# A change to a kernel

A Trainium2 kernel in raw Bass. Each change is traced through the code before it is run; then its result is given, and at the end why.

## The inputs

From the reference program:

~~~python
kernel_name = 'mk_xattn_ffn_d4_seqx_r8_a664a6'
~~~

The reference program's inputs, by name, type and shape:

~~~text
x: float32 [8, 128, 128]
ctx_1024: float32 [8, 128, 128]
mask_Bx1xSxS2_bk0: bool [8, 1, 128, 128]
L0_xattn_Wq: float32 [128, 128]
L0_xattn_Wk: float32 [128, 128]
L0_xattn_Wv: float32 [128, 128]
L0_xattn_Wo: float32 [128, 128]
L0_ffn_Ws: float32 [128, 8]
L0_ffn_bs: float32 [8]
L0_ffn_W1: float32 [8, 128, 512]
L0_ffn_b1: float32 [8, 512]
L0_ffn_W2: float32 [8, 512, 128]
L0_ffn_b2: float32 [8, 128]
L1_xattn_W_q: float32 [128, 128]
L1_xattn_W_k: float32 [128, 128]
L1_xattn_W_v: float32 [128, 128]
L1_xattn_W_proj: float32 [128, 128]
L1_xattn_b_proj: float32 [128]
L1_ffn_w_gate: float32 [384, 128]
L1_ffn_w_up: float32 [384, 128]
L1_ffn_w_down: float32 [128, 384]
L2_xattn_Wq: float32 [128, 128]
L2_xattn_bq: float32 [128]
L2_xattn_Wkv: float32 [128, 256]
L2_xattn_bkv: float32 [256]
L2_xattn_Wo: float32 [128, 128]
L2_xattn_bo: float32 [128]
L2_ffn_centroids: float32 [8, 128]
L2_ffn_ln_g: float32 [8, 128]
L2_ffn_ln_b: float32 [8, 128]
L2_ffn_W1: float32 [8, 128, 512]
L2_ffn_b1: float32 [8, 512]
L2_ffn_W2: float32 [8, 512, 128]
L2_ffn_b2: float32 [8, 128]
L3_xattn_Wq: float32 [16, 128, 8]
L3_xattn_bq: float32 [16, 8]
L3_xattn_Wk: float32 [16, 128, 8]
L3_xattn_bk: float32 [16, 8]
L3_xattn_Wv: float32 [16, 128, 8]
L3_xattn_bv: float32 [16, 8]
L3_xattn_Wo: float32 [128, 128]
L3_xattn_bo: float32 [128]
L3_ffn_routers: float32 [4, 128, 16]
L3_ffn_W1: float32 [16, 128, 512]
L3_ffn_W2: float32 [16, 512, 128]
~~~

## The kernel

This version passes the check below. Parts that the changes do not touch are left out, as marked.

~~~python
import concourse.bass as bass
from concourse import mybir
from contextlib import ExitStack
F32 = mybir.dt.float32
BF16 = mybir.dt.bfloat16
I32 = mybir.dt.int32
U32 = mybir.dt.uint32
U8 = mybir.dt.uint8
ALU = mybir.AluOpType
ACT = mybir.ActivationFunctionType
AX = mybir.AxisListType
P = 128
B = 8
D = 128
# ... lines 15 to 19 left out
F = 512
FC = F // P
QF = 384
QC = QF // P
# ... lines 24 to 32 left out
ORDER = [g for n in range(GS) for g in (n, GS + 2 * n, GS + 2 * n + 1)]
# ... lines 34 to 40 left out
BITS = [26, 22, 18, 14, 10, 6, 2, 0]
# ... lines 42 to 65 left out
        self.before, self.par = before, par
# ... lines 67 to 77 left out
EARLY = 3
TIE = -(2.0 ** -25)
NEARLY = 1.0 - 2.0 ** -11
def build(nc, a, out):
    ctx = ExitStack()
    with ctx:
# ... lines 84 to 86 left out
        def S(name):
            if name not in sems:
                sems[name] = ctx.enter_context(nc.semaphore(name))
            return sems[name]
# ... lines 91 to 93 left out
        xn = sb("xn", [P, B, D])
# ... lines 95 to 103 left out
        scr = sb("scr", [P, 3 * QC * B * P])
# ... lines 105 to 129 left out
        ident = sb("ident", [P, P])
# ... lines 131 to 141 left out
        mv = sb("mv", [P, B, 2])
        rstds = sb("rstds", [P, 2, B])
        rstd, s2 = rstds[:, 0, :], rstds[:, 1, :]
        m2 = sb("m2", [P, B])
# ... lines 146 to 148 left out
        wqr = big[:, 2 * E8 * F + 1280:2 * E8 * F + 2432].rearrange("p (n k) -> p n k", n=3)
# ... lines 150 to 171 left out
        before = sb("before", [P, E16 + 1])
# ... lines 173 to 204 left out
        kv = sb("kv", [P, len(BITS)], I32)
# ... lines 206 to 253 left out
        wqT = sb("wqT", [P, 3, QF])
        wqTf = wqT[:, :, :].rearrange("p n k -> p (n k)")
# ... lines 256 to 263 left out
        QG, QU, QV = (scr[:, QC * B * P * n:QC * B * P * (n + 1)].rearrange("p (c t) -> p c t", c=QC) for n in range(3))
        QGi, QUi, QVi = (t.bitcast(I32) for t in (QG, QU, QV))
        PAIRS = [slice(2 * c, 2 * c + 2) for c in range(QC)]
        GU = [(0, 0, 0), (1, 2, 0), (2, 4, 0), (0, 1, 1), (1, 3, 1), (2, 5, 1)]
        magic, unmagic = wrc[:, 0:1], wrc[:, 1:2]
        psum = ctx.enter_context(nc.psum_tensor("psum", [P, 8, 512], F32))
        bank = [psum[:, n, :] for n in range(8)]
# ... lines 271 to 286 left out
        def pool_rstd(pool, link, n, i):
            t = slice(PARTS[n][i].start, PARTS[n][i].stop)
            pool.wait_ge(S("var_ready"), part(n, i))
            if n == XL[1]:
                link(pool, pool.tensor_tensor(rstd[:, t], mv[:, t, 1], eps1[:, t], ALU.add))
            else:
                link(pool, pool.tensor_scalar(rstd[:, t], mv[:, t, 1], EPS, None, ALU.add))
            pool.tensor_tensor(rstd[:, t], rstd[:, t], half[:, t], ALU.pow).then_inc(S("rstd_ready"), 1)
        def pool_two_norms(pool, link, n, i):
            t = slice(PARTS[n][i].start, PARTS[n][i].stop)
            pool.wait_ge(S("var_ready"), part(n, i))
            pool.tensor_scalar(rstd[:, t], mv[:, t, 1], EPS, None, ALU.add)
            link(pool, pool.tensor_scalar(s2[:, t], mv[:, t, 1], 1.0 + EPS, EPS * EPS, ALU.mult, ALU.add))
            pool.tensor_tensor(rstds[:, :, t], rstds[:, :, t],
                               half[:, t].unsqueeze(1).to_broadcast([P, 2, t.stop - t.start]), ALU.pow
                               ).then_inc(S("rstd_ready"), 1)
            pool.wait_ge(S("rstd_ready"), part(n, i))
            pool_shift(pool, link, s2, t)
        def pool_shift(pool, link, by, t):
            link(pool, pool.tensor_tensor(m2[:, t], mv[:, t, 0], by[:, t], ALU.mult))
            pool.tensor_scalar(m2[:, t], m2[:, t], -1.0, None, ALU.mult).then_inc(S("norm2_ready"), 1)
# ... lines 308 to 321 left out
        def act_xT(act, L, k):
            t = XT_PARTS[k]
            act.wait_ge(S("xT_ps"), 5 * CHOICE[L] + k + 2)
            act.activation(xnT[:, P * t.start:P * t.stop], bank[XT_BANK[k]][:, 0:P * len(t)], ACT.Copy
                           ).then_inc(S("xT_copied"), 1)
        def act_attention(act, L):
            n0 = B * L
            def copy_queries(which):
                for n in which:
                    h, c = n // 2, n % 2
                    act.wait_ge(S("q_ps"), 4 * L + n + 1)
                    act.activation(QT[:, c, 4 * h:4 * h + 4, :].rearrange("p b k -> p (b k)"), bank[4 + n],
                                   ACT.Identity, bias=bcol[:, L, c:c + 1]).then_inc(S("q_copied"), 1)
            def exp(i, c):
# ... lines 336 to 338 left out
                act.activation(PT[i % 2][:, c, :], pair(WU), ACT.Exp, scale=SCALE
                               ).then_inc(S(f"exp{c}"), 1)
            def copy_oU(i):
# ... lines 342 to 344 left out
                act.activation(oU[:, :], bank[6], ACT.Copy).then_inc(S("oU_copied"), 1)
            def copy_oT(i):
                act.wait_ge(S("oT_ps"), n0 + i + 1)
                act.activation(oT[:, :], outs(i)[:, 0:P], ACT.Copy).then_inc(S("oT_copied"), 1)
            if L != 2:
                act_keys(act, L, 4)
            for n in range(2):
                act.wait_ge(S("xnT_ps"), 2 * XT[L] + n + 1)
                act.activation(xnT[:, 512 * n:512 * n + 512], bank[6 * n], ACT.Copy).then_inc(S("xnT_copied"), 1)
# ... lines 354 to 373 left out
        def part_variance(dve, link, n, i, last):
            link(dve, last)
            for b in PARTS[n][i]:
                last = dve.bn_aggr(mv[:, b, :], stats[:, b, :])
            last.then_inc(S("var_ready"), 1)
        def normalise_tiles(dve, n, i, src, dst, tiles):
            dve.wait_ge(S("rstd_ready"), part(n, i))
            for b in tiles:
                dve.tensor_scalar(dst[:, b, :], src[:, b, :], mv[:, b, 0:1], rstd[:, b:b + 1],
                                  ALU.subtract, ALU.mult).then_inc(S("xn_ready"), 1)
        def sum_and_normalise(dve, link, n, add):
# ... lines 385 to 387 left out
            for i, tiles in enumerate(HALVES):
                normalise_tiles(dve, n, i, x, xn, tiles)
# ... lines 390 to 403 left out
        def dve_attention(dve, link, L):
# ... lines 405 to 438 left out
            n = XL[L] + 1
# ... lines 440 to 452 left out
            for i in range(B + 2):
# ... lines 454 to 465 left out
                if i == B + 1:
                    normalise_tiles(dve, n, 0, x, xn, range(0, EARLY if L in CHOICE else 6))
# ... lines 468 to 485 left out
            if L not in CHOICE:
                normalise_tiles(dve, n, 1, x, xn, PARTS[n][1])
        def normalise_rest(dve, L):
            n = XL[L] + 1
            if L < 3:
                normalise_tiles(dve, n, 0, x, xn, range(EARLY, 6))
            normalise_tiles(dve, n, 1, x, xn, PARTS[n][1])
        def unread(pe, b, n):
            for _ in range(n):
                pe.matmul(bank[b], identb[:, :], spareb, start=True, stop=True)
# ... lines 496 to 498 left out
        def pe_xnT(pe, ready, n):
            for b in range(B):
                if b == ENDED[0].stop:
                    unread(pe, 5, 5)
                pe.wait_ge(S(ready), n + b + 1)
                ins = pe.transpose(bank[b // 4][:, P * (b % 4):P * (b % 4) + P], xn[:, b, :], ident[:, :])
# ... lines 505 to 517 left out
        def act_keys(act, L, first):
            for n in range(4):
                h, c = n // 2, n % 2
                act.wait_ge(S("k_ps"), 4 * L + n + 1)
                act.activation(KT[:, c, 4 * h:4 * h + 4, :].rearrange("p b k -> p (b k)"), bank[first + n],
                               ACT.Identity, bias=bcol[:, 4 + L, c:c + 1]).then_inc(S("k_copied"), 1)
        def pe_attention(pe, L):
            n0 = B * L
            if L == 1:
# ... lines 527 to 529 left out
                pe.wait_ge(S("late_copied"), 1)
# ... lines 531 to 539 left out
            def phase(p):
                i, e = p // 2, p % 2
                j, d = (p - 3) // 2, (p - 3) % 2
                scoring, weighing = i < B, 0 <= j < B
                if scoring and i > 0:
                    pe.wait_ge(S(f"max{e}"), n0 + i)
                if weighing and d == 0:
                    pe.wait_ge(S("qa_ready"), n0 + j + 1)
                    if j > 0:
                        pe.wait_ge(S("exp1"), n0 + j)
                if weighing and d == 1:
                    pe.wait_ge(S("exp0"), n0 + j + 1)
                for c in range(2):
                    if scoring:
                        if i == 0:
                            pe.wait_ge(S("q_copied"), 4 * L + c + 1)
                        pe.wait_ge(S(f"km_ready{c}"), n0 + i + 1)
                        for r in range(2):
                            rows = slice(32 * (2 * r + e), 32 * (2 * r + e) + 32)
                            ins = pe.matmul(bank[2 * e + r][:, 2 * P * c:2 * P * c + 2 * P], QT[rows, c, i, :],
                                            Km[rows, i % KB, c, :, :].rearrange("p v k -> p (v k)"),
                                            start=c == 0, stop=L > 1, skip_group_check=True)
                        if c == 1 and L != 1:
                            ins.then_inc(S(f"scores{e}"), 1)
                    if weighing:
                        for v in range(2):
                            for r in range(2):
                                rows = slice(32 * (2 * r + d), 32 * (2 * r + d) + 32)
                                k = P * (2 * c + v)
                                ins = pe.matmul(bank[WU + r][:, k:k + P], Km[rows, j % KB, c, v, :], Qa[rows, c, :],
                                                start=c == 0 and v == 0, stop=L > 1, skip_group_check=True)
                        if c == 1 and L > 1:
                            ins.then_inc(S(f"weights_ps{d}"), 1)
                if weighing and L == 1:
                    for r in range(2):
                        ins = pe.matmul(bank[WU + r].rearrange("p (j q) -> p j q", j=4), fill[:, j, :],
                                        identb[:, :].unsqueeze(1).to_broadcast([P, 4, P]),
                                        start=False, stop=True, skip_group_check=True)
                    ins.then_inc(S(f"weights_ps{d}"), 1)
                if scoring and L == 1:
                    for r in range(2):
                        ins = pe.matmul(bank[2 * e + r].rearrange("p (j k) -> p j k", j=4), identb[:, :],
                                        fill[:, i, :].unsqueeze(1).to_broadcast([P, 4, P]),
                                        start=False, stop=True, skip_group_check=True)
                    ins.then_inc(S(f"scores{e}"), 1)
            def mask_weights(j, d):
                for r in range(2):
                    for v in range(HV):
                        k = P * (HV * r + v)
                        ins = pe.matmul(bank[WU + r][:, P * v:P * v + P], ind[:, j % 2, d, k:k + P], identb[:, :],
                                        start=False, stop=True, skip_group_check=True)
                ins.then_inc(S(f"weights_ps{d}"), 1)
# ... lines 592 to 597 left out
            def turn_maxima(i):
# ... lines 599 to 602 left out
                for c in range(2):
                    ins = pe.transpose(max_bank(i)[:, P * c:P * c + P], Mpf[:, P * c:P * c + P], ident[:, :])
# ... lines 605 to 616 left out
            def turn_outputs(i):
# ... lines 618 to 620 left out
                for g in range(4):
                    ins = pe.transpose(turned(i)[:, P * g:P * g + P], oU[:, P * g:P * g + P], ident[:, :])
                ins.then_inc(S("avs_ps"), 1)
            def out_transpose(i):
                pe.wait_ge(S("o_ready"), n0 + i + 1)
                pe.transpose(outs(i)[:, 0:P], o_sb[:, :], ident[:, :]).then_inc(S("oT_ps"), 1)
# ... lines 627 to 630 left out
            def turn(n):
                for b in HALVES[n]:
                    pe.wait_ge(S("xn_ready"), XR[L] + b + 1)
                    ins = pe.transpose(bank[6 * n][:, P * (b % 4):P * (b % 4) + P], xn[:, b, :], ident[:, :])
# ... lines 635 to 639 left out
            if L == 2:
                unread(pe, 5, 12)
# ... lines 642 to 645 left out
                if L == 1:
                    pe.wait_ge(S("x_combined"), 2)
                for n in range(2, 4):
                    project(wk, ctxT, n).then_inc(S("k_ps"), 1)
            if L == 3:
                pe.wait_ge(S("x_plus"), 1)
                unread(pe, 0, 14)
            turn(0)
            queries(0)
            queries(1)
            if L == 0:
                pe.wait_ge(S("k_copied"), 4 * L + 3)
                turn(1)
            phase(0)
            if L == 0:
                queries(2)
            pe.wait_ge(S("v_copied"), L + 1)
            phase(1)
            if L > 0:
                pe.wait_ge(S("k_copied"), 4 * L + 3)
                turn(1)
            if L == 0:
                queries(3)
                pe.wait_ge(S("q_copied"), 4 * L + 4)
                pe.wait_ge(S("consts"), 1)
                for c in range(2):
                    mask_zeros(0, c)
            phase(2)
            turn_maxima(0)
            def batch_with_zeros(i):
                phase(2 * i + 3)
                if i + 1 < B:
                    mask_zeros(i + 1, 0)
                mask_weights(i, 0)
                if i > 0:
                    attend(i - 1, 0)
                    attend(i - 1, 1)
                if i > 1:
# ... lines 684 to 693 stand in the diff
                    attend(i, 0)
                if i > 0:
                    turn_outputs(i - 1)
            def batch(i):
                phase(2 * i + 3)
                if i == 0:
                    queries(2)
                    queries(3)
                if i == B - 1 and L == 1:
                    unread(pe, 0, 4)
                if i > 0:
                    attend(i - 1, 0)
                    attend(i - 1, 1)
                if i > 1:
                    out_transpose(i - 2)
                phase(2 * i + 4)
                if i == 0:
                    pe.wait_ge(S("q_copied"), 4 * L + 4)
                if i > 1:
                    out_project(i - 2)
                if i + 1 < B:
                    turn_maxima(i + 1)
                if i == 0:
                    unread(pe, 7, 2)
                if i == B - 1:
                    if L == 1:
                        unread(pe, 0, 2)
                    attend(i, 0)
                if i > 0:
                    turn_outputs(i - 1)
            for i in range(B):
                if L == 0:
                    batch_with_zeros(i)
                else:
                    batch(i)
            def turn_x(k):
                t = XT_PARTS[k]
                pe.wait_ge(S("x_res"), n0 + t.stop)
                for b in t:
                    ins = pe.transpose(bank[XT_BANK[k]][:, P * (b - t.start):P * (b - t.start) + P], x[:, b, :], ident[:, :])
                ins.then_inc(S("xT_ps"), 1)
            def sum_router():
                pe.wait_ge(S("consts"), 3)
                pe.wait_ge(*{0: (S("ld_b0"), 64), 2: (S("late_copied"), 2), 3: (S("ld_rw16"), 16)}[L])
# ... lines 738 to 756 left out
            else:
                unread(pe, 0, 2)
            turn_outputs(B - 1)
            out_project(B - 2)
            if L in CHOICE:
                turn_x(1)
                unread(pe, 6, 2)
            else:
                unread(pe, 0, 4)
# ... lines 766 to 768 left out
            else:
                unread(pe, 0, 2)
# ... lines 771 to 777 left out
            else:
                unread(pe, 0, 3)
# ... lines 780 to 784 left out
        def pe_blocks(pe, m, pick):
            n0 = m.before
            w1, w2 = W1[m.layer], W2[m.layer]
            def tokens(j, p):
# ... lines 789 to 791 left out
                pe.transpose(bank[0][:, 0:P], xs[:, p, :], ident[:, :]).then_inc(S("xsT_ps"), 1)
# ... lines 793 to 797 left out
            def transposes(j):
# ... lines 799 to 801 left out
                for c in range(FC):
                    ins = pe.transpose(bank[2][:, P * c:P * c + P], hs[:, P * c:P * c + P], ident[:, :])
# ... lines 804 to 844 left out
        def dve_blocks(dve, link, m, hots, chosen):
# ... lines 846 to 856 left out
            def hidden(j):
                e = expert(dve, m, j)
                dve.wait_ge(S("h_ps"), n0 + j + 1)
                bias = b1r[:, bass.ds(e, 1), :].rearrange("p a f -> p (a f)")
                if due(n0 + j):
                    dve.wait_ge(S("h_ready"), n0 + j)
                dve.tensor_tensor(hb[:, :], bank[1], bias, ALU.add).then_inc(S("hb_ready"), 1)
            def outputs(j, p):
                e = expert(dve, m, j)
                bias = b2r[:, e, :]
# ... lines 867 to 872 left out
                dve.tensor_tensor(ys[:, p, :], bank[3][:, 0:D], bias, ALU.add).then_inc(S("y_ready"), 1)
# ... lines 874 to 890 left out
        def pe_prefix(pe, E, own_marked=False):
            pe.matmul(bank[5][:, 0:B * E], tri[:, :], ohb[:, 0:B * E], start=True, stop=False)
            if own_marked:
                pe.matmul(bank[5][:, 0:B * E], own[:, :], ohb[:, 0:B * E], start=False, stop=False)
            for b in range(B - 1):
                n = B - 1 - b
                pe.matmul(bank[5][:, E * b + E:B * E].rearrange("p (b e) -> p b e", b=n), onesb[:, :],
                          ohb[:, E * b:E * b + E].unsqueeze(1).to_broadcast([P, n, E]),
                          start=False, stop=b == B - 2)
            for b in range(B):
                ins = pe.matmul(bank[5][:, 256:256 + E], onesb[:, :], ohb[:, E * b:E * b + E],
                                start=b == 0, stop=b == B - 1)
            return ins
        def dve_softmax(dve, link, k, E, bias):
            v = lambda t: t[:, 0:B * E].rearrange("p (b e) -> p b e", b=B)
            dve.wait_ge(S("logits"), k.logits + 1)
            dve.wait_ge(S("rstd_ready"), part(XL[0] + 1, 1))
            link(dve, dve.tensor_tensor(v(lg), v(bank[4]), rstd[:, :].unsqueeze(2).to_broadcast([P, B, E]), ALU.mult))
            link(dve, dve.tensor_tensor(v(lg), v(lg), bias.unsqueeze(1).to_broadcast([P, B, E]), ALU.add))
            link(dve, dve.tensor_reduce(r1[:, 0:B].unsqueeze(2), v(lg), AX.X, ALU.max))
            dve.tensor_tensor(v(lg), v(lg), r1[:, 0:B].unsqueeze(2).to_broadcast([P, B, E]), ALU.subtract
                              ).then_inc(S("logits_shifted"), 1)
            dve.wait_ge(S("logits_exp"), k.exps + 1)
            link(dve, dve.tensor_reduce(r1[:, 0:B].unsqueeze(2), v(lt), AX.X, ALU.add))
            link(dve, dve.reciprocal(r1[:, 0:B], r1[:, 0:B]))
            for b in HALVES:
                t, n = slice(b.start, b.stop), len(b)
                r1w = r1[:, t].unsqueeze(2).to_broadcast([P, n, E]).unsqueeze(3).to_broadcast([P, n, E, ROWS])
                dve.tensor_tensor(probs[:, t], v(lt)[:, t].unsqueeze(3).to_broadcast([P, n, E, ROWS]), r1w, ALU.mult
                                  ).then_inc(S("probs"), 1)
        def act_softmax(act, k, E):
            act.wait_ge(S("logits_shifted"), k.exps + 1)
            act.activation(lt[:, 0:B * E], lg[:, 0:B * E], ACT.Exp).then_inc(S("logits_exp"), 1)
        def pe_choice(pe):
            pe_later_weights(pe)
            for b in range(B):
                pe.wait_ge(S("probs"), b // 4 + 1)
                ins = pe.transpose(bank[6 + b // 4][:, P * (b % 4):P * (b % 4) + P],
# ... lines 929 to 940 stand in the diff
                         ).then_inc(S("pick_ps"), 1)
            pe.wait_ge(S("pick_step"), 2)
            pe_prefix(pe, E16).then_inc(S("pick_ps"), 1)
            pe.wait_ge(S("tokens_numbered"), 3)
            def pick(e):
                pe.wait_ge(S("pick_step"), e + 3)
                if e > 1:
                    pe.wait_ge(S("indices"), e - 1)
                for b in range(B):
                    ins = pe.matmul(bank[5 - e % 2][:, 320 + 5 * e:325 + 5 * e], hot[:, e, b, :], tv[:, e, b, :],
                                    start=b == 0, stop=b == B - 1)
                ins.then_inc(S("pick_ps"), 1)
            for e in range(3):
                pick(e)
                if e > 0:
                    unread(pe, 3, 4 * e)
            pe.wait_ge(S("sums_clear"), 1)
            pe_blocks(pe, M0, pick)
        def dve_digits(dve, link):
            dve.wait_ge(S("rows_numbered"), 1)
            for r, bit in enumerate(BITS):
                dve.tensor_scalar(kv[:, r:r + 1], iotp[:, :], ROWS - 1 if r + 1 < len(BITS) else 3, bit,
                                  ALU.bitwise_and, ALU.logical_shift_left)
            link(dve, dve.memset(lowf[:, 0:1], 0.0))
            for r in range(WHOLE):
                last = dve.tensor_scalar(kvm[:, r:r + 1], kv[:, r + 1:r + 2], -2.0 ** BITS[r], None, ALU.add)
# ... lines 967 to 973 stand in the diff
            def test(r, limit):
                link(dve, dve.tensor_scalar(above, rows, limit.bitcast(F32), None, ALU.is_ge, ALU.add,
                                            accum_out=cnt[:, :]))
                dve.tensor_scalar(enough[:, :], cnt[:, :], CAP - 0.5, 0.25 if r + 1 == len(BITS) else 2.0 ** BITS[r],
                                  ALU.is_ge, ALU.mult).then_inc(S("enough"), 1)
            limit = kv[:, 0:1]
            for r in range(WHOLE):
                test(r, limit)
                if r > 0:
                    link(dve, dve.scalar_tensor_tensor(lowf[:, 0:1], digit(r - 1), -2.0 ** BITS[r - 1], lowf[:, 0:1], ALU.add, ALU.add))
                link(dve, dve.tensor_tensor(lowf[:, 1:2], lowf[:, 0:1], kvm[:, r:r + 1], ALU.add))
                dve.wait_ge(S("digit_ps"), r + 1)
                link(dve, dve.tensor_tensor(cand, digit(r), lowf[:, 1:2], ALU.add))
                limit = cand
            r = WHOLE
            test(r, cand)
            link(dve, dve.scalar_tensor_tensor(lowf[:, 0:1], digit(r - 1), -2.0 ** BITS[r - 1], lowf[:, 0:1], ALU.add, ALU.add))
            link(dve, dve.tensor_scalar(lowf[:, 1:2], lowf[:, 0:1], -2.0 ** BITS[r], None, ALU.add))
            dve.wait_ge(S("digit_ps"), r + 1)
            link(dve, dve.tensor_tensor(low, digit(r), lowf[:, 1:2], ALU.add))
            link(dve, dve.tensor_tensor(cand, low, kv[:, r + 1:r + 2], ALU.bitwise_or))
            for r in range(WHOLE + 1, len(BITS)):
                test(r, cand)
                if r + 1 < len(BITS):
                    link(dve, dve.tensor_tensor(base, low, kv[:, r + 1:r + 2], ALU.bitwise_or))
                dve.wait_ge(S("digit_ps"), r + 1)
                link(dve, dve.tensor_scalar(delta, digit(r), -2.0 ** BITS[r], None, ALU.add))
                if r + 1 < len(BITS):
                    link(dve, dve.tensor_tensor(cand, base, delta, ALU.bitwise_or))
                    link(dve, dve.tensor_tensor(low, low, delta, ALU.bitwise_or))
                else:
                    dve.tensor_tensor(low, low, delta, ALU.bitwise_or).then_inc(S("pick_step"), 1)
            dve.memset(psum[:, 6:8, :], 0.0).then_inc(S("sums_clear"), 1)
            over = ohb[:, 0:B * E16].rearrange("p (b g e) -> p b g e", b=B, g=2)
            dve.wait_ge(S("pick_ps"), 1)
            limits = bank[4][:, P:2 * P].rearrange("p (e k) -> p e k", e=E8)[:, :, 0].unsqueeze(1).to_broadcast([P, B, E8])
            dve.tensor_tensor(over[:, :, 0, :], prob1, limits, ALU.is_gt)
# ... lines 1011 to 1042 left out
            sum_and_normalise(dve, link, XL[1], add)
# ... lines 1044 to 1051 left out
            link(pool, pool.tensor_scalar(eps1[:, :], unmasked[:, :], -2.0 ** 20, EPS, ALU.mult, ALU.add))
            link(pool, pool.iota(toki, [[1, B * P]], 0, 0))
            pool.tensor_copy(tokf, toki).then_inc(S("tokens_numbered"), 1)
            pool.tensor_copy(same.rearrange("p (e k) -> p e k", e=HC), hmask[:, :].unsqueeze(2).to_broadcast([P, HC, ROWS])
                             ).then_inc(S("tokens_numbered"), 1)
            pool.tensor_scalar(tv[:, :, :, 0], blank[:, 0, 0:B].unsqueeze(1).to_broadcast([P, E8, B]), float(B * P), None,
                               ALU.subtract)
            pool.tensor_copy(tv[:, :, :, 1], row[:, 0:1].unsqueeze(2).to_broadcast([P, E8, B]))
            pool.wait_ge(S("probs"), 2)
            p = prob1.rearrange("p b e -> p e b")
            link(pool, pool.tensor_copy(tv[:, :, :, 2], p))
            link(pool, pool.tensor_tensor(prest, p, tv[:, :, :, 2], ALU.subtract))
            link(pool, pool.tensor_copy(tv[:, :, :, 3], prest))
            link(pool, pool.tensor_tensor(prest, prest, tv[:, :, :, 3], ALU.subtract))
            pool.tensor_copy(tv[:, :, :, 4], prest).then_inc(S("tokens_numbered"), 1)
            pool.wait_ge(S("xn_stored"), 16)
            for j in range(B):
                pool.wait_ge(S("indices"), j + 1)
                gather(j)
        def dve_quantised_weights(dve, link):
            v = wqr[:, :, :].rearrange("p n (k i) -> p (n k) i", i=32)
            wide = lambda t: t[:, :].unsqueeze(2).to_broadcast([P, 36, 32])
            flat = wqr[:, :, :].rearrange("p n k -> p (n k)")
            dve.wait_ge(S("ld_wqr"), 48)
            link(dve, dve.tensor_reduce(wsc[:, :].unsqueeze(2), v, AX.X, ALU.max, apply_absolute_value=True))
            link(dve, dve.tensor_scalar(wsc[:, :], wsc[:, :], 1.0 / WMAX, TINY, ALU.mult, ALU.max))
            link(dve, dve.reciprocal(wrc[:, :], wsc[:, :]))
            link(dve, dve.tensor_tensor(v, v, wide(wrc), ALU.mult))
            link(dve, dve.tensor_scalar(flat, flat, WMAX, -WMAX - 1.0, ALU.min, ALU.max))
            link(dve, dve.tensor_scalar(flat, flat, MAGIC, MAGIC, ALU.add, ALU.subtract))
            dve.tensor_tensor(v, v, wide(wsc), ALU.mult).then_inc(S("wq4"), 1)
        def pe_later_weights(pe):
            pe.wait_ge(S("ld_wt"), 80)
            for n in range(4):
                ins = pe.transpose(bank[2][:, P * n:P * n + P], wraw[:, 6 + n, :], ident[:, :])
            ins.then_inc(S("late_ps"), 1)
            pe.wait_ge(S("ld_e8w"), 48)
# ... lines 1089 to 1100 stand in the diff
                act.activation(dst, bank[2][:, P * n:P * n + P].rearrange("p (h d) -> p h d", h=H), ACT.Copy)
            act.activation(wv[:, 1, :], bank[2][:, 2 * P:3 * P], ACT.Copy)
            act.activation(wo[:, 1, :], bank[2][:, 3 * P:4 * P], ACT.Copy).then_inc(S("late_copied"), 1)
            act.wait_ge(S("late_ps"), 2)
# ... lines 1105 to 1113 stand in the diff
            if unit is not None:
                link(dve, dve.tensor_scalar(am[:, 4:5], unit, 1.0 / QMAX, None, ALU.mult))
            dst = scale_of(k)
            dve.wait_ge(S("max_all_ps"), k + 1)
            link(dve, dve.tensor_reduce(am[:, 5:6], bank[7][:, 0:P], AX.X, ALU.max))
            by = 1.0 / QMAX if unit is None else am[:, 4:5]
            link(dve, dve.tensor_scalar(dst[:, 0:1], am[:, 5:6], by, TINY, ALU.mult, ALU.max))
            ins = dve.reciprocal(dst[:, 1:2], dst[:, 0:1])
            if unit is not None:
                link(dve, ins)
                ins = dve.tensor_scalar(dst[:, 1:2], dst[:, 1:2], unit, None, ALU.mult)
            ins.then_inc(S("q_scale"), 1)
            dve.wait_ge(S("q_scale"), k + 1)
            return dst
        def pe_scale(pe, k):
            pe.wait_ge(S("row_max"), k + 1)
            pe.matmul(bank[7][:, 0:P], am[:, 6:7].to_broadcast([P, P]), ident[:, :], start=True, stop=True
                      ).then_inc(S("max_all_ps"), 1)
        def dve_quantised(dve, link):
            dve.memset(magic, MAGIC)
            dve.memset(unmagic, -MAGIC)
            dve.wait_ge(S("xn_ready"), 32)
            dve.tensor_reduce(am[:, 6:7], xn[:, :, :].rearrange("p b d -> p (b d)"), AX.X, ALU.max,
                              apply_absolute_value=True).then_inc(S("row_max"), 1)
            qx = dve_scale(dve, link, 0)
            h0, h1 = xnT[:, 0:512], xnT[:, 512:1024]
            dve.wait_ge(S("xnT_ps"), 5)
            link(dve, dve.tensor_scalar(h0, bank[0], qx[:, 1:2], MAGIC, ALU.mult, ALU.add))
            dve.tensor_scalar(h0, h0, MAGIC, None, ALU.subtract).then_inc(S("xnT_copied"), 1)
            dve.wait_ge(S("act_scaled"), 1)
            dve.tensor_scalar(h1, h1, MAGIC, None, ALU.subtract).then_inc(S("xnT_copied"), 1)
            def row_max_products(which):
                for n in range(6):
                    dve.wait_ge(S("gu_ps"), 6 * which + n + 1)
                    c, k, h = GU[n] if which == 0 else GU[n // 2 + 3 * (n % 2)]
                    last = dve.tensor_reduce(rs[:, n:n + 1], bank[k], AX.X, ALU.max, apply_absolute_value=True)
                link(dve, last)
# ... lines 1151 to 1161 left out
            def largest_of_all():
                dve.tensor_reduce(am[:, 6:7], rs[:, 0:QC], AX.X, ALU.max).then_inc(S("row_max"), 1)
# ... lines 1164 to 1167 left out
            for c in range(1, QC):
# ... lines 1169 to 1174 left out
            for c in range(QC):
# ... lines 1176 to 1194 left out
            sum_and_normalise(dve, link, XL[2], add)
        def act_quantised(act):
# ... lines 1197 to 1199 left out
            act.activation(xnT[:, 512:1024], bank[1], ACT.Identity, scale=scale_of(0)[:, 1:2], bias=magic
# ... lines 1201 to 1204 left out
            for c in range(1, QC):
                act.activation(QGi[:, c, :].rearrange("p (h n) -> p h n", h=2), psum[:, PAIRS[c], :], ACT.Copy,
                               scale=qg[:, 1:2]).then_inc(S("gate2_taken"), 1)
            for c in range(QC):
# ... lines 1209 to 1212 left out
                act.activation(QV[:, c, :], QGi[:, c, :], ACT.Sigmoid, scale=qg[:, 0:1]).then_inc(S("act_step"), 1)
                act.wait_ge(S("act_step"), c + 1)
                act.activation(QVi[:, c, :], QV[:, c, :], ACT.Copy, scale=65536.0).then_inc(S("sigmoid_whole"), 1)
            act.wait_ge(S("q_scale"), 3)
            for c in range(QC):
                act.activation(QUi[:, c, :].rearrange("p (h n) -> p h n", h=2), psum[:, PAIRS[c], :], ACT.Copy,
                               scale=scale_of(2)[:, 1:2]).then_inc(S("up_taken"), 1)
            act.wait_ge(S("q_scale"), 4)
            for c in range(1, QC):
                act.activation(QVi[:, c, :], QV[:, c, :], ACT.Copy, scale=scale_of(3)[:, 1:2]).then_inc(S("act_scaled"), 1)
            b1p = bank[6][:, 0:FC * E8].rearrange("p (c e) -> p c e", c=FC)
            act.wait_ge(S("b1_folded_ps"), 1)
            act.activation(b1rows, bank[6][0:E8, :], ACT.Copy).then_inc(S("b1_copied"), 1)
            act.wait_ge(S("b1_folded_ps"), 2)
            act.activation(nb1[:, 0:FC, :], b1p, ACT.Copy, scale=-1.0)
            act.wait_ge(S("b1z_clear"), 1)
            act.activation(b1z[:, :, :, E8 - 1], b1p, ACT.Copy).then_inc(S("b1_copied"), 1)
            act_keys(act, 2, 2)
            act.wait_ge(S("q_scale"), 5)
            act.activation(QV[:, 2, :], QV[:, 2, :], ACT.Identity, scale=scale_of(4)[:, 1:2], bias=magic
                           ).then_inc(S("act_step"), 1)
            act.wait_ge(S("act_step"), QC + 1)
            act.activation(QV[:, 2, :], QV[:, 2, :], ACT.Identity, bias=unmagic).then_inc(S("act_scaled"), 1)
# ... lines 1236 to 1241 left out
        def pe_quantised(pe):
            def fold_b1_rows(experts):
                y = bank[6][0:E8, :]
                for e in experts:
                    if e == 0:
                        pe.matmul(y, ident[0:E8, 0:E8], b8[:, :], start=True, stop=False)
# ... lines 1248 to 1252 left out
            def turn_b1():
                pe.wait_ge(S("b1_copied"), 1)
                for c in range(FC):
                    ins = pe.matmul(bank[6][:, E8 * c:E8 * c + E8], b1rows[:, P * c:P * c + P], ident[0:E8, 0:E8],
                                    start=True, stop=True)
                ins.then_inc(S("b1_folded_ps"), 1)
            def product(which, n):
                c, k, h = GU[n]
                pe.matmul(bank[k], wqT[:, which, P * c:P * c + P], xnT[:, 512 * h:512 * h + 512], start=True, stop=True
# ... lines 1262 to 1265 left out
            pe_xnT(pe, "xn_ready", 3 * B)
            pe_scale(pe, 0)
            unread_beside(pe, 12)
            pe.wait_ge(S("late_copied"), 5)
# ... lines 1270 to 1275 left out
            for c in range(QC):
# ... lines 1277 to 1285 left out
            pe.wait_ge(S("up_taken"), QC)
# ... lines 1287 to 1289 left out
            unread(pe, 0, 2)
# ... lines 1291 to 1293 left out
            for c, n in ((0, 0), (0, 1), (1, 0), (2, 0), (1, 1), (2, 1)):
                if c == 0:
                    pe.wait_ge(S("o_whole"), n + 1)
                elif c == 1:
# ... lines 1298 to 1300 left out
                for b in HALVES[n]:
                    ins = pe.matmul(bank[n][:, P * (b % 4):P * (b % 4) + P], QV[:, c, P * b:P * b + P],
                                    wqT[:, 2, P * c:P * c + P], start=c == 0 and b % 4 == 0, stop=c == QC - 1,
                                    skip_group_check=True)
                if c == QC - 1:
# ... lines 1306 to 1336 left out
        def logits_due(li, part):
            return 3 if li == 0 else 2 * li + 2 + part
# ... lines 1339 to 1350 left out
        def act_stage(act, li, d):
# ... lines 1352 to 1356 left out
            for u, e in enumerate(staged_experts(mybir.EngineType.Activation, li, d)):
                ins = act.activation(W2d[d % len(W2d)][:, F * u:F * u + F], W2[k.layer][:, bass.ds(e * F, F)], ACT.Copy)
# ... lines 1359 to 1373 left out
        def act_routed(act):
            def normalise_again(i):
                act.wait_ge(S("norm2_ready"), i + 1)
                for b in PARTS[XL[2] + 1][i]:
                    act.activation(xn2[:, b, :], x[:, b, :], ACT.Identity, scale=s2[:, b:b + 1], bias=m2[:, b:b + 1]
                                   ).then_inc(S("xn2_ready"), 1)
            normalise_again(0)
            for n in range(2):
                act.wait_ge(S("ohT_ps"), n + 1)
                act.activation(ohT[:, 512 * n:512 * n + 512], bank[6 + n][0:E8, :], ACT.Copy).then_inc(S("ohT_copied"), 1)
            normalise_again(1)
            act.wait_ge(S("ld_e2"), 16 * (1 + FC))
            def hidden(g):
# ... lines 1387 to 1390 left out
                act.activation(hsg[:, g % 2, :], bank[1 + g % 2], ACT.Copy).then_inc(S("h_ready"), 1)
                if g == 3:
                    act.wait_ge(S("b2_folded_ps"), 1)
                    act.activation(b2p[:, :], bank[7][0:E8, P:P + D], ACT.Copy).then_inc(S("b2_folded"), 1)
            def outputs(g):
                act.wait_ge(S("y_ps"), chain_group(-1, g) + 1)
                act.activation(ysg[:, g, :], out_bank(-1, g)[:, 0:D], ACT.Copy).then_inc(S("y_ready"), 1)
            act_steps(act, -1, hidden, outputs)
        def act_layer(act, li):
            k = LAY[li + 1]
            nt = OLD[li]
            if li == 0:
                act.wait_ge(S("norm2_ready"), len(ENDED) + 1)
                for b in range(EARLY, 6):
                    act.activation(xn[:, b, :], x[:, b, :], ACT.Identity, scale=rstd[:, b:b + 1], bias=m2[:, b:b + 1]
# ... lines 1406 to 1417 left out
            def outputs(g):
# ... lines 1419 to 1421 left out
                act.activation(rows[:, g, 0:D], out_bank(li, g)[:, 0:D], ACT.Copy,
                               scale=wslot[:, ORDER[g]:ORDER[g] + 1]).then_inc(S("y_ready"), 1)
# ... lines 1424 to 1550 left out
        def dve_routed(dve, link):
# ... lines 1552 to 1572 left out
            normalise_rest(dve, 2)
# ... lines 1574 to 1614 left out
            for t in ([xn[:, 0:4, :].rearrange("p b d -> p (b d)"), xn[:, 4:8, :].rearrange("p b d -> p (b d)")],
# ... lines 1616 to 1630 left out
            sum_and_normalise(dve, link, XL[3], add)
        def marked_due(li, part):
            return 2 if li == 0 else 2 * li + 1 + part
        def dve_choose(dve, link, li, part, tiles):
# ... lines 1635 to 1638 left out
            dve.wait_ge(S("logits"), logits_due(li, part))
            logits = bank[4 if part == 0 else 0]
            link(dve, dve.tensor_reduce(best.unsqueeze(2), cut(logits), AX.X, ALU.max))
            link(dve, dve.tensor_tensor(cut(lg), cut(logits), wide, ALU.subtract))
            if li == 0:
                dve.wait_ge(S("rstd_ready"), sum(len(n) for n in PARTS))
                link(dve, dve.tensor_tensor(cut(lg), cut(lg), rstd[:, :].unsqueeze(2).to_broadcast([P, n, E]), ALU.mult))
# ... lines 1646 to 1652 left out
        def dve_layer(dve, link, li):
# ... lines 1654 to 1686 left out
            if li == 0:
                normalise_rest(dve, 3)
# ... lines 1689 to 1719 left out
            for t in range(k.nb + 1):
# ... lines 1721 to 1729 left out
                if t > 2:
                    if li == NT - 1:
                        sum_output(t - 3)
                    elif t < k.nb:
# ... lines 1734 to 1752 left out
        def pe_turn_hidden(pe, li, g):
# ... lines 1754 to 1757 left out
            for c in range(FC):
                ins = pe.transpose(bank[[3, 6][g % 2]][:, P * c:P * c + P], hsg[:, g % 2, P * c:P * c + P], ident[:, :])
            ins.then_inc(S("hT_ps"), 1)
        def pe_outputs(pe, li, g):
# ... lines 1762 to 1767 left out
            elif g > 1:
# ... lines 1769 to 1778 left out
        def pe_tokens(pe, li, g, buffer):
            pe.wait_ge(S(f"rows_in{g % XG}"), rows_in(li, g))
            pe.wait_ge(S("xsT_copied"), chain_group(li, g))
            pe.transpose(bank[0][:, 0:P], buffer, ident[:, :]).then_inc(S("xsT_ps"), 1)
        def pe_routed(pe):
            k = M1
            unread(pe, 2, 4)
# ... lines 1786 to 1791 left out
            def fold_b2(experts):
                y = bank[7][0:E8, P:P + D]
                for e in experts:
                    if e == 0:
                        pe.wait_ge(S("ohT_copied"), 2)
                        pe.matmul(y, ident[0:E8, 0:E8], b28[:, :], start=True, stop=False, skip_group_check=True)
# ... lines 1798 to 1807 left out
            unread(pe, 2, 3)
# ... lines 1809 to 1835 left out
        def pe_layer(pe, li):
# ... lines 1837 to 1839 left out
            def turn_rows(g):
                n = chain_group(li, g)
                pe.wait_ge(S("y_ready"), n + 1)
                pe.transpose(out_bank(li, g)[:, P:2 * P], rows[:, g, 0:D], ident[:, :]).then_inc(S("yT_ps"), 1)
# ... lines 1844 to 1851 left out
            if li == 0:
                unread(pe, 6, 4)
# ... lines 1854 to 1867 left out
            else:
                prefix(range(FIRST), FIRST)
                unread(pe, 6, 3)
                pe.wait_ge(S("onehot"), marked_due(li, 1))
                prefix(range(FIRST, nt), nt + 1).then_inc(S("counts"), 1)
            unread(pe, 6, 11 if li == 0 else 15)
# ... lines 1874 to 1882 left out
            unread(pe, 6, 14)
# ... lines 1884 to 1926 left out
        def _(sp):
# ... lines 1928 to 1939 left out
            for n, k in enumerate(["w_gate", "w_up"]):
                sp.dma_start(wqr[:, n, :].rearrange("p (t i) -> p t i", t=QC),
                             a["L1_ffn_" + k].rearrange("(t p) i -> p t i", p=P)).then_inc(S("ld_wqr"), 16)
            sp.dma_start(wqr[:, 2, :], a["L1_ffn_w_down"]).then_inc(S("ld_wqr"), 16)
# ... lines 1944 to 1987 left out
            sp.wait_ge(S("xn_ready"), 2 * B)
            sp.dma_start(xn_d[0:B * P, :].rearrange("(b p) d -> p b d", p=P), xn[:, :, :]).then_inc(S("xn_stored"), 16)
            sp.wait_ge(S("w_pad"), len(PAD))
            sp.wait_ge(S("late_ps"), 5)
# ... lines 1992 to 2009 left out
            sp.wait_ge(S("xn_ready"), 7 * B + EARLY)
            sp.wait_ge(S("xn2_ready"), B + 6 - EARLY)
            store_rows(0, xn, ENDED[0])
            sp.wait_ge(S("xn_ready"), 7 * B + EARLY + 2)
            store_rows(0, xn, ENDED[1])
# ... lines 2015 to 2018 left out
        def _(pool):
# ... lines 2020 to 2025 left out
            link(pool, pool.memset(ident[:, :], 0.0))
            pool.affine_select(out=ident[:, :], in_=ident[:, :], compare_op=ALU.not_equal, fill=1.0,
# ... lines 2028 to 2041 left out
            pool_rstd(pool, link, XL[0], 0)
# ... lines 2043 to 2049 left out
            pool.tensor_copy(identb[:, :], ident[:, :]).then_inc(S("consts"), 1)
# ... lines 2051 to 2066 left out
            pool.tensor_scalar(own[:, :], identb[:, :], OWN, None, ALU.mult)
            pool.memset(ohb[:, :], 0.0)
            pool.memset(padrow[:, 0:2 * D], 0.0)
            pool.memset(padrow[:, 2 * D:RW], float(PAD_ID))
            for n, spare_rows in enumerate((B * P, NG * P)):
                pool.tensor_scalar(offs[:, n, :], iot[:, 0:NG], float(P), -float(spare_rows), ALU.mult, ALU.add)
                pool.memset(zrow[:, n, 0:NG], float(spare_rows))
                pool.memset(zrow[:, n, NG:2 * NG], 0.0)
            link(pool, pool.tensor_scalar(tiles[:, :], iot[:, 0:B], float(P), None, ALU.mult))
            link(pool, pool.tensor_scalar(ids[:, :, :], tiles[:, :].unsqueeze(2).to_broadcast([P, B, RW - 2 * D]), row[:, 0:1], None,
                                          ALU.add))
            pool.tensor_scalar(tiles[:, :], iot[:, 0:B], float(P), OWN - P * (B + GS), ALU.mult, ALU.add
                               ).then_inc(S("consts"), 1)
            for L in range(4):
                first = [KB, 0, 2, 1][L]
                if L == 2:
                    pool.wait_ge(S("o_whole"), 3)
                if L > 0:
                    pool_attention(pool, L, range(first))
                if L > 0:
                    for i in range(2):
                        pool_rstd(pool, link, XL[L], i)
                    pool.wait_ge(S("xn_ready"), XR[L] + B)
                pool_attention(pool, L, range(first, B))
                if L == 0:
                    pool.wait_ge(S("ld_mask"), 16)
                    link(pool, pool.tensor_scalar(fill[:, :, :], mask8[:, :, :], 1.0, -FILL, ALU.subtract, ALU.mult))
                    of, n = fill, P // 2
                    while n > 0:
                        link(pool, pool.tensor_tensor(sums[:, :, 0:n], of[:, :, 0:n], of[:, :, n:2 * n], ALU.add))
                        of, n = sums, n // 2
                    link(pool, pool.tensor_scalar(unmasked[:, :], sums[:, :, 0], FILL * (P - 0.5), FILL, ALU.is_le, ALU.mult))
                    pool.tensor_tensor(fill[:, :, :], fill[:, :, :], unmasked[:, :].unsqueeze(2).to_broadcast([P, B, P]),
                                       ALU.subtract).then_inc(S("fill_ready"), 1)
                for i in range(2):
                    (pool_two_norms if L == 2 else pool_rstd)(pool, link, XL[L] + 1, i)
                    if L == 3 and i == 0:
# ... lines 2104 to 2109 stand in the diff
                if L == 1:
                    pool_quantised(pool)
                if L == 2:
                    pool.wait_ge(S("spare_cleared"), 16 * 5)
                    pool_routed(pool)
                if L == 3:
                    for li in range(NT):
                        pool_layer(pool, link, li)
        @block.scalar
        def _(act):
            act.dma_start(x[:, :, :], a["x"].rearrange("b p d -> p b d")).then_inc(S("ld_x"), 16)
            for n, k in enumerate(["L0_xattn_Wq", "L0_xattn_Wk"]):
                act.dma_start(wraw[:, n, :], a[k]).then_inc(S("ld_w0"), 16)
            for n in range(2):
                act.wait_ge(S("ctx_ps"), n + 1)
                act.activation(ctxT[:, 512 * n:512 * n + 512], bank[n], ACT.Copy).then_inc(S("ctx_copied"), 1)
            act.wait_ge(S("ctx_ps"), 3)
            act.activation(bcol[:, :, :].rearrange("p n c -> p (n c)"), bank[2][:, 0:16], ACT.Copy
                           ).then_inc(S("ctx_copied"), 1)
            for L in range(4):
                act_attention(act, L)
                if L == 0:
                    act_softmax(act, M0, E8)
                    act_later_weights(act)
                    act_blocks(act, M0)
                if L == 1:
                    act_quantised(act)
                if L == 2:
                    act_routed(act)
                if L == 3:
                    for li in range(NT):
                        act_layer(act, li)
        @block.vector
        def _(dve):
            link = Link(S("dve_step"))
            dve_digits(dve, link)
            dve.wait_ge(S("ld_x"), 16)
            for L in range(4):
                if L == 0:
                    part_variance(dve, link, 0, 0, tile_stats(dve, range(B), x))
                    normalise_tiles(dve, 0, 0, x, xn, range(B))
# ... lines 2151 to 2163 left out
        def _(pe):
            pe.wait_ge(S("ident_ready"), 1)
            pe.wait_ge(S("ld_ctx"), 16)
            for b in range(B):
                ins = pe.transpose(bank[b // 4][:, P * (b % 4):P * (b % 4) + P], craw[:, b, :], ident[:, :])
# ... lines 2169 to 2172 left out
            pe.transpose(bank[2][:, 0:2 * 8], brow[:, :, :].rearrange("p h r -> p (h r)"), ident[0:2 * 8, 0:2 * 8]
# ... lines 2174 to 2191 left out
XL = [0, 2, 4, 6]
# ... lines 2193 to 2195 left out
def part(n, i):
    return sum(len(PARTS[m]) for m in range(n)) + i + 1
# ... lines 2198 to 2214 left out
~~~

## The check

Each version is built for the chip and then run in the instruction-level simulator with its race detector on. The run must end, and the outputs must be finite and agree with the reference within bounds. A version can fail by a data race, a semaphore race, a deadlock, NaN or inf, wrong values, a read of memory that it has not written, or a refusal by the build. The simulator fills memory that was never written with NaN and refuses most reads of bytes that still belong to an earlier tile.

## Change 1, to the kernel above

~~~diff
--- before.py
+++ after.py
@@ -684,10 +684,10 @@
                     out_transpose(i - 2)
                 if i + 1 < B:
                     mask_zeros(i + 1, 1)
+                phase(2 * i + 4)
+                mask_weights(i, 1)
                 if i > 1:
                     out_project(i - 2)
-                phase(2 * i + 4)
-                mask_weights(i, 1)
                 if i + 1 < B:
                     turn_maxima(i + 1)
                 else:
@@ -929,12 +929,16 @@
                                    probs[:, b, :, :].rearrange("p e k -> p (e k)"), ident[:, :])
             ins.then_inc(S("probsT"), 1)
             pe.wait_ge(S("tokens_numbered"), 2)
-            pe.wait_ge(S("late_copied"), 5)
+            pe.wait_ge(S("late_copied"), 2)
+            pe.wait_ge(S("wq4"), 1)
             for r in range(len(BITS)):
                 pe.wait_ge(S("enough"), r + 1)
                 pe.matmul(bank[4 + r % 2][:, 400 + r:401 + r], same[:, :], enough[:, :], start=True, stop=True
                           ).then_inc(S("digit_ps"), 1)
-                if r + 1 < len(BITS):
+                if r < 3:
+                    pe_turn_quantised(pe, r)
+                    unread(pe, 0, 2)
+                elif r + 1 < len(BITS):
                     unread(pe, 0, 4)
             pe.wait_ge(S("pick_step"), 1)
             pe.transpose(bank[4][:, P:2 * P], low.bitcast(F32).to_broadcast([P, P]), ident[:, :]
@@ -967,7 +971,6 @@
             link(dve, last)
         def dve_choice(dve, link):
             dve_softmax(dve, link, M0, E8, bs8[:, :])
-            normalise_rest(dve, 0)
             rows = psum[:, 6:8, :].rearrange("p a n -> p (a n)")
             digit = lambda r: bank[4 + r % 2][:, 400 + r:401 + r]
             dve.wait_ge(S("probsT"), 1)
@@ -1089,12 +1092,11 @@
             for n in range(3):
                 ins = pe.transpose(bank[3][:, E8 * n:E8 * n + E8], e8w[:, n, :], ident[0:E8, 0:E8])
             ins.then_inc(S("late_ps"), 1)
-            unread(pe, 5, 8)
-            pe.wait_ge(S("wq4"), 1)
-            for n in range(3):
-                for t in range(QC):
-                    ins = pe.transpose(bank[[0, 1, 5][n]][:, P * t:P * t + P], wqr[:, n, P * t:P * t + P], ident[:, :])
-                ins.then_inc(S("late_ps"), 1)
+            unread(pe, 5, 6)
+        def pe_turn_quantised(pe, n):
+            for t in range(QC):
+                ins = pe.transpose(bank[1 + n][:, P * t:P * t + P], wqr[:, n, P * t:P * t + P], ident[:, :])
+            ins.then_inc(S("late_ps"), 1)
         def act_later_weights(act):
             act.wait_ge(S("late_ps"), 1)
             for n, dst in enumerate((wq[:, 1, :, 0:DH], wk[:, 1, :, 0:DH])):
@@ -1105,9 +1107,13 @@
             act.activation(lnT[:, :, :].rearrange("p n e -> p (n e)"), bank[3][:, 0:2 * E8], ACT.Copy)
             act.activation(nb1[:, FC, :], bank[3][:, 0:E8], ACT.Copy)
             act.activation(rw[:, 1, :], bank[3][:, 2 * E8:3 * E8], ACT.Copy).then_inc(S("late_copied"), 1)
+            act.wait_ge(S("shift0_ready"), 1)
+            for b in range(EARLY, B):
+                act.activation(xn[:, b, :], x[:, b, :], ACT.Identity, scale=rstd[:, b:b + 1], bias=m2[:, b:b + 1]
+                               ).then_inc(S("xn_ready"), 1)
             for n in range(3):
                 act.wait_ge(S("late_ps"), n + 3)
-                act.activation(wqT[:, n, :], bank[[0, 1, 5][n]][:, 0:QF], ACT.Copy).then_inc(S("late_copied"), 1)
+                act.activation(wqT[:, n, :], bank[1 + n][:, 0:QF], ACT.Copy).then_inc(S("late_copied"), 1)
         def scale_of(k):
             return qs[:, k, :] if k < 3 else qo[:, k - 3, :]
         def dve_scale(dve, link, k, unit=None):
@@ -2104,6 +2110,9 @@
                         pool.wait_ge(S("rstd_ready"), part(XL[L] + 1, i))
                         pool_shift(pool, link, rstd, slice(EARLY, 6))
                 if L == 0:
+                    pool.wait_ge(S("rstd_ready"), part(XL[0] + 1, 1))
+                    link(pool, pool.tensor_tensor(m2[:, EARLY:B], mv[:, EARLY:B, 0], rstd[:, EARLY:B], ALU.mult))
+                    pool.tensor_scalar(m2[:, EARLY:B], m2[:, EARLY:B], -1.0, None, ALU.mult).then_inc(S("shift0_ready"), 1)
                     pool.wait_ge(S("ld_w"), 16 * (len(PAD) - 2))
                     pad(PAD[2:])
                     pool_choice(pool, link)
~~~

### Trace

1. The hunks in order.
 - Hunk 1, `batch_with_zeros` (PE, L = 0): `phase(2 * i + 4)` and `mask_weights(i, 1)` now precede `out_project(i - 2)`.
 - Hunk 2, `pe_choice`: the wait `late_copied` 5 becomes `late_copied` 2 plus `wq4` 1. `pe_turn_quantised(pe, r)` runs inside the digit loop for r = 0, 1, 2, followed by unread writes to bank 0.
 - Hunk 3, `dve_choice`: `normalise_rest(dve, 0)` goes, and with it five `xn_ready` increments.
 - Hunk 4, `pe_later_weights`: the wqr transposes leave. The new helper writes banks 1, 2, 3 instead of 0, 1, 5, and eight unread matmuls become six.
 - Hunk 5, `act_later_weights`: waits on `shift0_ready`, writes xn tiles 3 to 7 with `xn_ready` increments, then copies wqT from banks 1, 2, 3.
 - Hunk 6, Pool at L = 0: builds m2 for tiles 3 to 7 and increments `shift0_ready`.

2. Hunk 1. At i = 0 and 1 there is no `out_project`, so nothing moves. At i = 4 the order becomes `out_transpose(2)`, `mask_zeros(5, 1)`, `phase(12)`, `mask_weights(4, 1)`, `out_project(2)`. Phase 12 has i = 6, e = 0, j = 4, d = 1 and waits on `max0` 6, `exp0` 5 and `km_ready`. At i = 7, phase 18 scores nothing, since 9 is not below 8; it has j = 7, d = 1, waits `exp0` 8, and `out_project(5)` follows. Could an awaited value need `out_project(i - 2)` first? `batch`, used for L > 0 with the same `dve_attention` and `act_attention` functions, places `phase(2 * i + 4)` before `out_project(i - 2)`. The bodies that could add an L = 0 dependence are left out. The printed lines give no cycle.

3. Hunk 3 and hunk 5, the `xn_ready` count. Norm 0 gives 8 and the DVE's `range(0, EARLY)` gives 3, for 11. `range(EARLY, B)` on ACT gives 5, for 16. `sp.wait_ge(S("xn_ready"), 2 * B)` asks for 16. Is a mixed-engine count ambiguous? ACT's five follow `act_softmax`, which waited `logits_shifted`; the DVE raised that after its three EARLY tiles. Later DVE increments belong to norm 2, after the expert blocks. Those need gathers behind `pool.wait_ge(S("xn_stored"), 16)`, hence behind the store that waited for 16. The count is exact.

4. The new operands of the ACT normalisation. It reads x, rstd and m2, and m2 is written by Pool. Pool waits `rstd_ready` at part(1, 1), which covers both parts of norm 1. The first m2 operation is linked, and the second increments `shift0_ready`. ACT waits 1. The x tiles behind the statistics are ordered through `var_ready`, Pool, then `shift0_ready`. The value is x * rstd - mean * rstd, the same quantity as the DVE's subtract and multiply up to rounding. The ScalarE page of the Trainium skill gives func(scale * in + bias) with [128, 1] pointer operands, so both operands are legal. The earlier PE reads of xn for norm 0 precede `xnT_ps`, which ACT awaited in `act_attention`.

5. Could `shift0_ready` close a cycle? Pool increments it before `pool_choice`, after waiting only on its own `rstd_ready`. Those two `pool_rstd` calls wait on `var_ready`, raised by the DVE at the end of attention. No ACT wait in `act_later_weights` is behind that. ACT then waits `late_ps` 3, 4, 5, which PE raises at r = 0, 1, 2. PE needs `enough` 1 to 3 from the DVE and `wq4`. The old PE code demanded `wq4` before transposing probs, and the DVE waits `probsT` in `dve_choice`, so the DVE raises `wq4` before it needs that. There is no deadlock here.

6. First writes into banks 1, 2 and 3. Bank 2 holds the late weights and bank 3 the e8w transposes. ACT copies bank 2 and increments `late_copied` to 1, then copies bank 3 three times and increments to 2 on the last. The PSUM page of the Trainium skill states that the ScalarE queue is strict FIFO. PE waits `late_copied` 2 before r = 0, so both old contents have been read. Bank 1 was already overwritten at an earlier point of the old code. These writes close.

7. Digits use banks 4 and 5, columns 400 to 407. wqr no longer goes to bank 5, so no ACT read is pending there. The unread writes to bank 0 in the loop meet no wqT read either, since bank 0 is no longer a source.

8. The reads of banks 1, 2, 3 by ACT against what PE writes next. At r = 2, `pe_turn_quantised(pe, 2)` transposes into `bank[1 + 2]`, bank 3, and raises `late_ps` to 5. ACT, after its five normalisations and two copies, waits `late_ps` 5, reads `bank[3][:, 0:QF]` into `wqT[:, 2, :]`, and raises `late_copied` to 5. Which PE wait now stands between that read and PE's next write to bank 3? The old line was `late_copied` 5; it is now 2, already met before the transposes. The next printed wait for 5 is in `pe_quantised`, a layer later.

9. The path of PE after r = 2: `enough` 4 to 8 (DVE), `pick_step` 1 (DVE), the limits transpose, `pick_step` 2, the prefix, and `tokens_numbered` 3 (Pool, after `probs` 2 from the DVE). Then `pick(0)` waits `pick_step` 3 and writes bank 5. `pick(1)` waits `pick_step` 4 and writes bank 4. Next comes `if e > 0: unread(pe, 3, 4 * e)`. With e = 1 this issues four matmuls into bank 3, and `unread` contains no wait. Each is `pe.matmul(bank[b], identb[:, :], spareb, start=True, stop=True)`, a real write into the bank ACT reads.

10. Does any of those semaphores follow ACT's wqT copy? `enough` and the first `pick_step` are printed DVE increments, and `digit_ps` goes from PE back to the DVE. `probs` was raised before the digits. `tokens_numbered` on Pool waits only `probs` on its printed route. The `shift0_ready` edge runs from Pool to ACT, the wrong direction. The later `pick_step` increments sit in left-out lines near the one-hot work; the printed lines show no dependence on ACT there. ACT's own work after the copies is `act_blocks`, in program order behind them, and PE reaches `pe_blocks` only after this unread. The read and the write are unordered.

11. Would timing hide it? The DVE digit rounds r = 3 to 7 leave time, but the race detector judges ordering. The PSUM page of the Trainium skill also says that a TensorE write and a ScalarE read on one bank and quadrant at once collide, and asks for a semaphore guard by bank. All 128 partitions are involved. A delayed ACT could read unread products in place of weights.

12. Banks 1 and 2 afterwards. They are next used by `pe_blocks` for hidden products and transposes. The gathers wait for the xn store and hence for ACT's tiles, though not for the wqT copies. If the transposed tokens are copied by `act_blocks`, ACT's order would cover bank 1; those lines are left out. wqr is safe: SP waits `late_ps` 5 before going on.

13. Weighing. Hunk 1, the xn count, m2 and the first use of the banks close on printed lines. The fault met first is bank 3: ACT's copy for n = 2 against `unread(pe, 3, 4)` after `pick(1)`, with the wait that ordered them lowered from 5 to 2. It holds on every schedule as a missing order, unless a left-out DVE wait happens to pass through ACT. The forecast is a report of a data race on PSUM bank 3.

Verdict before the run: it fails with a data race (chance of passing: 24 in 100).

### Result

The version failed with a data race.

~~~text
PsumBankConflict: PSUM bank conflict (core 0): PE WRITE(psum) and the earlier Activation READ(psum) both use PSUM bank 3, partitions 0-31, and nothing orders them: the earlier instruction is Activation instruction #68 and engine PE is only synchronized with Activation instructions through #60.
Prior Instruction I-1374 : ACT Activation wait:S[late_ps]>=5 out=[dt.float32@wqT_set+768:[[1152, 128], [1, 384]]] in=[dt.float32@psum_set+1536:[[4096, 128], [1, 384]], 0, 1, 0] func=ActivationFunctionType.Copy  update:S[late_copied]++1
Current Instruction I-8454 :  PE Matmult out=[dt.float32@psum_set+1536:[[4096, 128], [1, 512]]] in=[dt.bfloat16@fill_set:[[1024, 128], [1, 512]], dt.bfloat16@identb_set:[[128, 128], [1, 128]]] start_tensor_calc=True stop_tensor_calc=True tile_size=(128, 128) tile_position=(0, 0) 
~~~

## Trying a fix

Steps 8 to 10 found this fault. The prior instruction, Activation #68, is the `wqT` copy for n = 2; PE's wait for `late_copied` 2 covers Activation only through #60 when `unread(pe, 3, 4 * e)` overwrites bank 3. PE needs `late_copied` 5 before the picks.

~~~diff
--- before.py
+++ after.py
@@ -947,4 +947,5 @@
             pe_prefix(pe, E16).then_inc(S("pick_ps"), 1)
             pe.wait_ge(S("tokens_numbered"), 3)
+            pe.wait_ge(S("late_copied"), 5)
             def pick(e):
                 pe.wait_ge(S("pick_step"), e + 3)
~~~

The count of 5 comes only after the last `wqT` copy, so the reads of banks 1, 2 and 3 precede both the unread writes and `pe_blocks`. PE has already raised `late_ps` 5, and Pool raises `shift0_ready` before `pool_choice`, so no printed cycle appears. What remains is a second race hidden behind the first, in the moved normalisation or in the left-out attention lines that hunk 1 reorders; the printed lines make either unlikely. Chance of passing: 86 in 100.

The patched version passed the check.

The run confirms the missing order behind ACT's third `wqT` copy; the patched version was not run on a chip. The patch cures the fault and keeps every hunk. It gives up any overlap of that copy with `pick(0)` and `pick(1)`, which use banks 5 and 4. A wait directly before `unread(pe, 3, 4 * e)` would order the same bank with less. The reordered phases of hunk 1 passed only together with the rest.

## Why change 1 failed

The deciding rule, that accesses to one bank and quadrant by two engines need an order, comes from the message and from the Trainium skill's PSUM page. Before the change the wait for `late_copied` 5 ahead of the digit loop protected the banks. The PSUM page says an overlap raises `PSUM_COLLISION` and colliding readers mostly get wrong data. A chip can be harmed. The digit rounds may often hide it by timing (not run).

The trace in hindsight. The forecast of the trace was right. Steps 8 to 10 decided it. The result settles the doubt of steps 10 and 13 about left-out lines: they gave PE no order behind ACT's last copy. Step 2's left-out attention bodies and step 12's left-out block lines were open. The patched version keeps the reordered phases of step 2 and passed, and its wait for 5 also covers banks 1 and 2 before the blocks. Step 12's possible second hazard is therefore absent there, whether or not the failing version had it.

To carry over. When a PSUM evacuation is moved to other banks and its completion wait is lowered or dropped, find the next access to each new bank by another engine, filler matmuls included, and what orders it behind the last read.
